# A change to a kernel

A Trainium2 kernel in raw Bass. Each change is traced through the code before it is run; then its result is given, and at the end why.

## The inputs

The reference program's inputs, by name, type and shape:

~~~text
L0_attn_x: float32 [2, 2048, 512]
L0_attn_conv_w: float32 [512, 1, 4]
L0_attn_conv_b: float32 [512]
L0_attn_xproj_w: float32 [160, 512]
L0_attn_dtproj_w: float32 [512, 128]
L0_attn_dtproj_b: float32 [512]
L0_attn_A_log: float32 [512, 16]
L0_attn_D_param: float32 [512]
L0_ffn_wg: float32 [512, 8]
L0_ffn_fc1_w: float32 [8, 512, 2048]
L0_ffn_fc1_b: float32 [8, 2048]
L0_ffn_fc2_w: float32 [8, 2048, 512]
L0_ffn_fc2_b: float32 [8, 512]
~~~

## The kernel

This version passes the check below. Parts that the changes do not touch are left out, as marked.

~~~python
from contextlib import ExitStack
import numpy as np
import concourse.bass as bass
from concourse import mybir
F32 = mybir.dt.float32
F32R = mybir.dt.float32r
I32 = mybir.dt.int32
ALU = mybir.AluOpType
ACT = mybir.ActivationFunctionType
AX = mybir.AxisListType.X
ds = bass.ds
P = 128
B, T, D = 2, 2048, 512
S = B * T
KT = D // P
N = 16
TAPS = 4
R = 128
E, HID = 8, 2048
CAP = 2 * S // E
CH = 512
NCH = S // CH
CPB = T // CH
TPC = CH // P
NT = S // P
TILES = CAP // P
QH = 512
NQ = HID // QH
HT = QH // P
HALO = TAPS - 1
EPS = 1e-5
TRASH = E * CAP
C_TAP, C_CONVB, C_DTB, C_ALOG = 0, TAPS, TAPS + 1, TAPS + 2
class Scratch:
    def __init__(self, nc):
        def dram(name, shape):
            return nc.dram_tensor(name, shape, F32).ap()
        self.xn = dram("xn_rows", (S, D))
        self.slots = dram("slot_table", (E * CAP + 2 * S, 2))
        self.y = dram("moe_rows", (S + CAP, D))
# ... lines 41 to 44 left out
def memory(nc, ctx):
    def sb(name, shape, dt=F32):
        return ctx.enter_context(nc.sbuf_tensor(name, shape, dt))
    def psum(name, shape):
        return ctx.enter_context(nc.psum_tensor(name, shape, F32))
    def sems(prefix, names):
        return {n: ctx.enter_context(nc.semaphore(prefix + n)) for n in names.split()}
    return sb, psum, sems
def apart(eng, sem):
    eng.sem_inc(sem, 1)
def front(nc, a, dr, keep):
    with ExitStack() as ctx:
        sb, psum, sems = memory(nc, ctx)
        ident, tri, ones = sb("f_ident", [P, P]), sb("f_tri", [P, P]), sb("f_ones", [P, P])
        wg = sb("wg_sb", [P, KT, E])
        xprojT = sb("xprojT_sb", [P, KT, R + 2 * N])
        dtprojT = sb("dtprojT_sb", [P, D])
# ... lines 62 to 65 left out
        vacant = sb("vacant_sb", [P, E, TILES, 2])
        filled = sb("filled_sb", [P, E, TILES, 2])
        xin = sb("xin_sb", [P, 2, TPC, D])
        xn = sb("xn_sb", [P, 2, TPC, D])
# ... lines 70 to 95 left out
        s_ = sems("f_", """early consts x_in0 x_in1 xn_out0 xn_out1 cleared stats moments power normed xT xT_copied
# ... lines 97 to 100 left out
        early = ((ident, "ident"), (wg, "wg"), (mhalf, "mhalf"))
# ... lines 102 to 113 left out
        def _(sp):
            for name, credits in (("xn_out0", 16), ("xn_out1", 16), ("delta_out", 16), ("u_out", 32)):
                sp.sem_inc(s_[name], credits)
            def load(ch, u):
                sp.wait_ge(s_["normed"], ch + 1)
                sp.dma_start(xin[:, u], a["x"][ds(ch, 1)].rearrange("o p j d -> p (o j) d")).then_inc(s_[f"x_in{u}"], 16)
            def store(ch, u):
                sp.wait_ge(s_["normed"], ch + 3)
                sp.dma_start(dr.xn[ds(ch * CH, CH)].rearrange("(j p) d -> p j d", p=P), xn[:, u]).then_inc(s_[f"xn_out{u}"], 16)
            for u in range(2):
                load(u, u)
            for name, group in (("early", early), ("consts", consts)):
                for dst, src in group:
                    sp.dma_start(dst[:], a[src]).then_inc(s_[name], 16)
# ... lines 128 to 135 left out
            sp.dma_start(dr.slots[0:TRASH].rearrange("(e p j) k -> p e j k", p=P, j=TILES), vacant[:]).then_inc(s_["defaults"], 16)
            for r in range(0, (S + CAP) // P, 8):
                sp.dma_start(dr.y[r * P:(r + 8) * P].rearrange("(r p) d -> p r d", p=P),
                             zeros[:].unsqueeze(1).to_broadcast([P, 8, D])).then_inc(s_["zeroed"], 16)
            def store_du(ch):
                sp.wait_ge(s_["delta"], 2 * ch + 3)
                apart(sp, s_["sp_at"])
                sp.dma_start(dr.delta[ds(ch, 1)].rearrange("o p k t -> p (o k) t"), ln[:]).then_inc(s_["delta_out"], 16)
                for n, h in enumerate(HALVES):
                    sp.wait_ge(s_["u_done"], 2 * ch + n + 2)
                    apart(sp, s_["sp_at"])
                    sp.dma_start(dr.u[ds(ch, 1), :, h].rearrange("o p k t -> p (o k) t"), u_now[:, h]).then_inc(s_["u_out"], 16)
# ... lines 148 to 150 left out
            sp.dma_start(filled[:], dr.slots[0:TRASH].rearrange("(e p j) k -> p e j k", p=P, j=TILES)).then_inc(s_["table"], 16)
            for ch in range(NCH - AHEAD, NCH):
                store_du(ch)
            sp.wait_ge(s_["zeroed"], 16 * ((S + CAP) // P // 8))
# ... lines 155 to 159 left out
        def _(pe):
            for name, credits in (("xT", KT + 1), ("lg", 1), ("proj", 1), ("dt", 1)):
                pe.sem_inc(s_[name], credits)
            pe.wait_ge(s_["early"], 16 * len(early))
            def turn(ch, u, i):
                pe.wait_ge(s_["normed"], ch + 3)
                for kt in range(KT):
                    pe.wait_ge(s_["xT_copied"], KT * ch + kt + 1)
                    for j in range(TPC):
                        mm = pe.transpose(pT[:, kt, j * P:(j + 1) * P], xn[:, u, j, kt * P:(kt + 1) * P], ident[:])
                    mm.then_inc(s_["xT"], 1)
            def logits_T(ch):
                pe.wait_ge(s_["xT_copied"], KT * ch + 2 * KT)
                pe.wait_ge(s_["lgT_copied"], ch + 1)
                for kt in range(KT):
                    mm = pe.matmul(pX[0:E, 0, :], wg[:, kt, :], xnT[:, ds(ch, 1), kt, HALO:], start=(kt == 0), stop=(kt == KT - 1))
                mm.then_inc(s_["lgT"], 1)
            def turn_logits(ch):
# ... lines 178 to 180 left out
                for j in range(TPC):
                    mm = pe.transpose(pX[:, 1, j * E:(j + 1) * E], lgT[:, j * P:(j + 1) * P], ident[0:E, 0:E])
                mm.then_inc(s_["lg"], 1)
# ... lines 184 to 197 left out
            for s in range(2):
                for k, w in enumerate((tri, ones)):
                    mm = pe.matmul(pC[:, s, k * NT * E:(k + 1) * NT * E], w[:], mask[s][:].rearrange("p t e -> p (t e)"), start=True, stop=True)
            mm.then_inc(s_["counted"], 1)
            def project(ch):
                pe.wait_ge(s_["bc_rows"], ch + 1)
                for kt in range(KT):
                    pe.wait_ge(s_["silu"], KT * ch + kt + 2)
                    xs = xnT[:, ds(ch, 1), kt, HALO:]
                    pe.matmul(pX[:, 0, :], xprojT[:, kt, 0:R], xs, start=(kt == 0), stop=(kt == KT - 1))
                    mm = pe.matmul(pX[0:2 * N, 1, :], xprojT[:, kt, R:R + 2 * N], xs, start=(kt == 0), stop=(kt == KT - 1))
                mm.then_inc(s_["proj"], 1)
            def widen_dt(ch):
                pe.wait_ge(s_["dtin"], ch + 1)
                for kt in range(KT):
                    pe.wait_ge(s_["dt_read"], KT * ch + kt + 1)
                    pe.matmul(pT[:, kt, :], dtprojT[:, kt * P:(kt + 1) * P], dtin[:], start=True, stop=True).then_inc(s_["dt"], 1)
# ... lines 215 to 218 left out
        def _(act):
            for name, credits in (("xT_copied", KT), ("lgT_copied", 1), ("lg_copied", 1), ("silu", 1), ("bc_rows", 1),
                                  ("dt_read", KT), ("bc_out", 16)):
                act.sem_inc(s_[name], credits)
            def copy_xT(ch):
                for kt in range(KT):
                    act.wait_ge(s_["xT"], KT * ch + KT + kt + 2)
                    act.activation(xnT[:, ds(ch, 1), kt, HALO:], pT[:, kt, :].unsqueeze(1), ACT.Copy)
                    act.activation(xnT[:, ds(ch + 1, 1), kt, 0:HALO], pT[:, kt, CH - HALO:].unsqueeze(1), ACT.Copy).then_inc(s_["xT_copied"], 1)
            def copy_lgT(ch):
                act.wait_ge(s_["lgT"], ch + 1)
                act.wait_ge(s_["lg"], ch + 1)
                act.activation(lgT[:], pX[0:E, 0, :], ACT.Copy).then_inc(s_["lgT_copied"], 1)
            def copy_lg(ch):
                act.wait_ge(s_["lg"], ch + 2)
                act.activation(logits[:, ds(TPC * ch, TPC), :], pX[:, 1, 0:TPC * E].rearrange("p (j e) -> p j e", e=E), ACT.Copy).then_inc(s_["lg_copied"], 1)
# ... lines 235 to 246 left out
            def silu(ch):
                for kt in range(KT):
                    act.wait_ge(s_["taps"], KT * (TAPS * ch + HALO) + kt + 1)
                    apart(act, s_["act_at"])
                    act.activation(xnT[:, ds(ch, 1), kt, HALO:], conv[:, kt, :].unsqueeze(1), ACT.Silu).then_inc(s_["silu"], 1)
            def copy_projection(ch):
                act.wait_ge(s_["proj"], ch + 2)
                act.wait_ge(s_["dt"], KT * ch + 1)
                act.activation(dtin[:], pX[:, 0, :], ACT.Copy).then_inc(s_["dtin"], 1)
                act.wait_ge(s_["bc_out"], 16 * ch + 16)
                act.activation(bcrows[:], pX[0:2 * N, 1, :], ACT.Copy).then_inc(s_["bc_rows"], 1)
            def softplus(ch):
                act.wait_ge(s_["soft"], 2 * ch + 2)
                for h in HALVES:
                    for kt in range(h.start, h.stop):
                        act.wait_ge(s_["dt"], KT * ch + kt + 2)
                        act.activation(z[:, kt, :], pT[:, kt, :], ACT.Identity, bias=chan[:, kt, C_DTB:C_DTB + 1]).then_inc(s_["dt_read"], 1)
# ... lines 264 to 270 left out
                for h in HALVES:
                    act.activation(ln[:, h], za[:, h], ACT.Ln, bias=1.0).then_inc(s_["lnz"], 1)
            def store_bc(ch):
                act.wait_ge(s_["bc_rows"], ch + 2)
                act.dma_start(dr.bc[ds(ch, 1)].rearrange("o n t -> n (o t)"), bcrows[:]).then_inc(s_["bc_out"], 16)
# ... lines 276 to 287 left out
        def _(pool):
            pool.sem_inc(s_["u_done"], 1)
            pool.wait_ge(s_["early"], 16 * len(early))
            def power(ch, i, u):
                pool.wait_ge(s_["moments"], ch + 1)
                apart(pool, s_["pool_at"])
                pool.tensor_copy(keep["mean"][:, ds(ch, 1), :], moments[:, u, :, 0].unsqueeze(1))
                pool.tensor_tensor(keep["rstd"][:, ds(ch, 1), :], moments[:, u, :, 1].unsqueeze(1), mhalf[:].unsqueeze(1), ALU.pow).then_inc(s_["power"], 1)
# ... lines 296 to 300 left out
            for ch in range(NCH):
# ... lines 302 to 307 left out
                pool.tensor_tensor(back[:, HALVES[0]], za[:, HALVES[0]], back[:, HALVES[0]], ALU.subtract).then_inc(s_["dropped"], 1)
# ... lines 309 to 313 left out
        def _(dve):
            dve.sem_inc(s_["normed"], 2)
            dve.sem_inc(s_["soft"], 2)
            dve.sem_inc(s_["delta"], 1)
            dve.memset(zeros[:], 0.0).then_inc(s_["cleared"], 1)
            def measure(ch, u, i):
# ... lines 320 to 330 left out
                dve.sem_inc(s_["moments"], 1)
            def norm(ch, u, i):
                dve.wait_ge(s_["power"], ch + 1)
                dve.wait_ge(s_[f"xn_out{u}"], 16 * i + 16)
                dve.wait_ge(s_["xT"], KT * ch + 1)
                for j in range(TPC):
                    op = dve.tensor_scalar(xn[:, u, j, :], xin[:, u, j, :], moments[:, u, j, 0:1], keep["rstd"][:].rearrange("p c j -> p (c j)")[:, ds(TPC * ch + j, 1)],
                                           ALU.subtract, ALU.mult)
# ... lines 339 to 348 left out
            def convolve(ch):
                dve.wait_ge(s_["silu"], KT * ch + 1)
                for k in range(TAPS):
                    for kt in range(KT):
                        x = xnT[:, ds(ch, 1), kt, HALO - k:HALO - k + CH]
                        c = conv[:, kt, :].unsqueeze(1)
                        tap = chan[:, kt, C_TAP + HALO - k:C_TAP + HALO - k + 1]
                        if k == 0:
                            op = dve.tensor_scalar(c, x, tap, chan[:, kt, C_CONVB:C_CONVB + 1], ALU.mult, ALU.add)
                        else:
                            dve.wait_ge(s_["taps"], KT * (TAPS * ch + k - 1) + kt + 1)
# ... lines 360 to 368 left out
            def wide(x):
                return x[:].unsqueeze(2).to_broadcast([P, NT, E])
            dve.wait_ge(s_["lg_copied"], NCH + 1)
            link(dve.tensor_reduce(c0[:], logits[:], AX, ALU.max))
            dve.tensor_tensor(rt[0][:], logits[:], wide(c0), ALU.subtract).then_inc(s_["shifted"], 1)
            dve.wait_ge(s_["exped"], 1)
            link(dve.tensor_reduce(c1[:], rt[1][:], AX, ALU.add))
            link(dve.reciprocal(c2[:], c1[:]))
            link(dve.tensor_tensor(rt[2][:], rt[1][:], wide(c2), ALU.mult))
            score = rt[2]
            for s in range(2):
                link(dve.tensor_reduce(best[s][:], score[:], AX, ALU.max))
                link(dve.tensor_tensor(rt[0][:], score[:], wide(best[s]), ALU.is_equal))
                link(dve.tensor_tensor(rt[0][:], rt[0][:], rev[:], ALU.mult))
                link(dve.tensor_reduce(pick[s][:], rt[0][:], AX, ALU.max))
                link(dve.tensor_tensor(mask[s][:], rev[:], wide(pick[s]), ALU.is_equal))
                if s == 0:
                    score = rt[3]
                    link(dve.scalar_tensor_tensor(out=score[:], in0=mask[0][:], scalar=-2.0, in1=rt[2][:], op0=ALU.mult, op1=ALU.add))
            dve.sem_inc(s_["masks"], 1)
            link(dve.tensor_tensor(c0[:], best[0][:], best[1][:], ALU.add))
            link(dve.tensor_scalar(c0[:], c0[:], 1e-9, None, ALU.max))
            link(dve.reciprocal(c1[:], c0[:]))
            for s in range(2):
                link(dve.tensor_tensor(entry[:, s, :, 1], best[s][:], c1[:], ALU.mult))
                link(dve.tensor_copy(entry[:, s, :, 0], tokens[:, 0, :]))
            dve.wait_ge(s_["counted"], 1)
            for s in range(2):
                link(dve.tensor_copy(tot[:], pC[:, s, NT * E:].rearrange("p (t e) -> p e t", e=E)))
                link(dve.tensor_tensor_scan(incl[s][:].rearrange("p e t -> p (e t)"), reset[:].rearrange("p e t -> p (e t)"),
                                            tot[:].rearrange("p e t -> p (e t)"), 0.0, ALU.mult, ALU.add))
                link(dve.tensor_tensor(excl[:], incl[s][:], tot[:], ALU.subtract))
                if s == 1:
                    link(dve.tensor_tensor(excl[:], excl[:], incl[0][:, :, NT - 1:NT].to_broadcast([P, E, NT]), ALU.add))
                link(dve.tensor_tensor(rt[0][:], pC[:, s, 0:NT * E].rearrange("p (t e) -> p t e", e=E), excl[:].rearrange("p e t -> p t e"), ALU.add))
                link(dve.tensor_tensor(rt[0][:], rt[0][:], mask[s][:], ALU.mult))
                link(dve.tensor_reduce(c0[:], rt[0][:], AX, ALU.add))
                link(dve.tensor_scalar(c1[:], pick[s][:], -float(CAP), float(E * CAP - 1), ALU.mult, ALU.add))
                link(dve.tensor_tensor(c1[:], c1[:], c0[:], ALU.add))
                link(dve.tensor_scalar(c2[:], c0[:], float(CAP), None, ALU.is_le))
                link(dve.tensor_tensor(c1[:], c1[:], tokens[:, 1 + s, :], ALU.subtract))
                link(dve.tensor_tensor(c1[:], c1[:], c2[:], ALU.mult))
                link(dve.tensor_tensor(c1[:], c1[:], tokens[:, 1 + s, :], ALU.add))
                link(dve.tensor_copy(place[:, s, :], c1[:]))
            dve.sem_inc(s_["placed"], 1)
            dve.wait_ge(s_["neg_a"], 1)
            link(dve.tensor_scalar(keep["neg_a"][:], keep["neg_a"][:], -1.0, None, ALU.mult))
            def soft(ch):
                for n, h in enumerate(HALVES):
                    dve.wait_ge(s_["expz"], 2 * ch + n + 1)
                    dve.wait_ge(s_["delta"], 2 * ch + 1)
                    dve.tensor_scalar(back[:, h], za[:, h], 1.0, -1.0, ALU.add, ALU.add).then_inc(s_["rounded"], 1)
                h = HALVES[1]
                dve.wait_ge(s_["rounded"], 2 * ch + 2)
                dve.tensor_tensor(back[:, h], za[:, h], back[:, h], ALU.subtract).then_inc(s_["dropped_dve"], 1)
                for h in HALVES[::-1]:
                    dve.wait_ge(s_["dropped" if h.start == 0 else "dropped_dve"], ch + 1)
                    dve.scalar_tensor_tensor(out=back[:, h], in0=z[:, h], scalar=0.0, in1=back[:, h], op0=ALU.max, op1=ALU.add).then_inc(s_["soft"], 1)
                dve.wait_ge(s_["soft"], 2 * ch + 4)
                for n, h in enumerate(HALVES):
                    dve.wait_ge(s_["lnz"], 2 * ch + n + 1)
                    dve.tensor_tensor(ln[:, h], ln[:, h], back[:, h], ALU.add).then_inc(s_["delta"], 1)
            for ch in range(1, AHEAD):
                convolve(ch)
            with dve.Fori(0, NCH - AHEAD) as ch:
                convolve(ch + AHEAD)
                soft(ch)
            for ch in range(NCH - AHEAD, NCH - 1):
                soft(ch)
            dve.wait_ge(s_["table"], 16)
            dve.tensor_copy(keep["add_row"][:, 0], vacant[:, 0, :, 0])
            dve.tensor_copy(keep["add_row"][:, 1:], filled[:, :, :, 0])
            dve.tensor_copy(keep["gate"][:], filled[:, :, :, 1])
            dve.tensor_scalar(keep["row"][:, E], vacant[:, 0, :, 0], float(S - 1), None, ALU.min)
            dve.tensor_scalar(keep["row"][:, 0:E], filled[:, :, :, 0], float(S - 1), None, ALU.min).then_inc(s_["indexed"], 1)
            soft(NCH - 1)
            dve.wait_ge(s_["indexed"], 1)
def main_loop(nc, a, dr, keep):
# ... lines 447 to 457 stand in the diff
        row_now = sb("row_now", [P, TILES], I32)
        add_now = sb("add_now", [P, TILES], I32)
        u, delta, s_acc = sb("u_sb", [P, KT, CH]), sb("delta_sb", [P, KT, CH]), sb("s_acc", [P, KT, CH])
        abuf = sb("a_sb", [P, 8, 2, CH])
        bbuf = sb("b_sb", [P, 2, 2, CH])
        bc = sb("bc_sb", [P, 2, 2, CH])
        state = sb("state", [P, N, KT])
        warm = sb("warm", [P, 2])
# ... lines 466 to 472 stand in the diff
        NH = 8 * NQ
        ON_POOL = (3, 7)
        PC = NH - len(ON_POOL) * NQ + 1
        PQ = 8 - len(ON_POOL)
        GC, GQ = NH - PC, len(ON_POOL)
        def on_pool(i, last):
            return i in ON_POOL and not (last and i == 7)
        def products(e, q, i):
            return PC * e + PQ * q + i + 1 - sum(g < i for g in ON_POOL)
        def pool_products(e, q, i):
            return GC * e + GQ * q + ON_POOL.index(i) + 1
        LATE = 7
        def chunks(eng, body):
            with eng.Fori(0, B) as b:
                with eng.Fori(0, CPB) as c:
                    body(b * CPB + c)
        def quarters(e, eng, quarter):
            quarter(e * NQ, 0, True, False)
            with eng.Fori(1, NQ - 1) as q:
                quarter(e * NQ + q, q, False, False)
            quarter(e * NQ + NQ - 1, NQ - 1, False, True)
        @block.sync
        def _(sp):
            sp.dma_start(ident[:], a["ident"]).then_inc(s_["ident"], 16)
            def chunk(e):
                def step_bc(q, k, first):
                    if k == 0:
                        sp.wait_ge(s_["product"], products(e - 1, NQ - 1, 5) + 4 if first else products(e, q - 1, 5) + 4)
                    elif k == 1 and first:
                        sp.wait_ge(s_["product"], PC * e + 4)
                    elif k == 1:
                        sp.wait_ge(s_["pool_product"], pool_products(e, q - 1, 7))
                    elif k == 2:
                        sp.wait_ge(s_["product"], products(e, q, 1) + 4)
                    else:
                        sp.wait_ge(s_["pool_product"], pool_products(e, q, 3))
                    n = q * 4 + k
# ... lines 510 to 519 stand in the diff
                def quarter(it, q, first, last):
                    weights(it, 0)
                    if first:
                        sp.wait_ge(s_["exp"], NH * e + 1)
                        sp.dma_start(delta[:], dr.delta[ds(e, 1)].rearrange("o p k t -> p (o k) t")).then_inc(s_["d_in"], 16)
                        load_u(0)
                    step_bc(q, 0, first)
                    if first:
                        load_u(1)
                        sp.wait_ge(s_["biased"], TILES * e + 1)
                        sp.dma_start(b2[:], a["fc2_b"][ds(e, 1)].to_broadcast([P, D])).then_inc(s_["b2_in"], 16)
                    weights(it, 1)
                    for k in range(1, 4):
                        step_bc(q, k, first)
                quarters(e, sp, quarter)
            chunks(sp, chunk)
        @block.tensor
        def _(pe):
# ... lines 538 to 548 stand in the diff
                    mm = pe.transpose(bank[:, kt * P:(kt + 1) * P], got[:, t % 4, kt * P:(kt + 1) * P], ident[:])
# ... lines 550 to 599 stand in the diff
                        act.wait_ge(s_["a_free"], 8 * it + i + 1)
                        for k in range(2):
                            kt = 2 * (i % 2) + k
                            col = q * 16 + (i // 2) * 4 + kt
                            op = act.activation(abuf[:, i, k, :], delta[:, kt, :], ACT.Exp,
                                                scale=keep["neg_a"][:].rearrange("p n k -> p (n k)")[:, ds(col, 1)])
                        op.then_inc(s_["exp"], 1)
                    tokens = first and not isinstance(e, int)
# ... lines 608 to 646 stand in the diff
                pool.tensor_copy(row_now[:], keep["row"][:, ds(e, 1), :].rearrange("p o j -> p (o j)")).then_inc(s_["staged"], 1)
            def gather(e, t):
                pool.wait_ge(s_["staged"], e + 1)
                pool.wait_ge(s_["x_turned"], TILES * e + t + 1)
                apart(pool, s_["pool_at"])
                pool.indirect_dma_start(got[:, t % 4, :], None, dr.xn, bass.IndirectOffsetOnAxis(ap=row_now[:, t:t + 1], axis=0)).then_inc(s_[f"x_got{t % 4}"], 16)
            def store_sum(e):
                for h in range(2):
                    pool.wait_ge(s_["a_free"], NH * e + 7 + h)
                    apart(pool, s_["pool_at"])
                    pool.dma_start(dr.s[ds(e, 1), :, 2 * h:2 * h + 2, :].rearrange("o p k t -> p (o k) t"),
                                   s_acc[:, 2 * h:2 * h + 2, :]).then_inc(s_["s_out"], 16)
            def stage_adds(e):
                pool.wait_ge(s_["acc_free"], 8 * NQ * e + 2)
                pool.tensor_copy(add_now[:], keep["add_row"][:, ds(e, 1), :].rearrange("p o j -> p (o j)")).then_inc(s_["add_staged"], 1)
                pool.wait_ge(s_["add_staged"], e + 1)
                apart(pool, s_["pool_at"])
            def add_tile(t):
                pool.indirect_dma_start(dr.y, bass.IndirectOffsetOnAxis(ap=add_now[:, t:t + 1], axis=0), part[:, t, :], None,
                                        compute_op=ALU.add).then_inc(s_[f"added{t // 4}"], 16)
            ADDS = {1: (0, 1), 2: (2, 3), 3: (4,), 4: (5, 6), 5: (7,)}
            GATHERS = {1: (0, 1), 2: (2,), 3: (3,), 5: (4, 5), 6: (6,), 7: (7,)}
            stage_rows(0)
            for t in range(TILES):
# ... lines 671 to 684 stand in the diff
                            pool.wait_ge(s_[f"u_in{i}"], 16 * e + 16)
                        if i % 2 == 0:
                            pool.wait_ge(s_[f"bc_in{m % 2}"], 16 * (2 * it + m // 2) + 16)
# ... lines 688 to 695 stand in the diff
                            multiply_c(it, i - 1)
                        if first:
                            if i == 1:
                                store_sum(e)
                                stage_adds(e)
                            for t in ADDS.get(i, ()):
                                add_tile(t)
                        if last:
                            if i == 0:
                                stage_rows(e + 1)
                            for t in GATHERS.get(i, ()):
                                gather(e + 1, t)
                quarters(e, pool, quarter)
            chunks(pool, chunk)
            pool.tensor_copy(add_now[:], keep["add_row"][:, NCH, :]).then_inc(s_["add_staged"], 1)
            pool.wait_ge(s_["add_staged"], NCH + 1)
            for t in range(TILES):
                pool.wait_ge(s_["acc_free"], 8 * NQ * NCH - 8 + t + 3)
                add_tile(t)
            store_sum(NCH)
            pool.wait_ge(s_["s_out"], 32 * (NCH + 1))
            for g in range(2):
                pool.wait_ge(s_[f"added{g}"], 64 * (NCH + 1))
        @block.vector
        def _(dve):
            dve.memset(warm[:], 0.0).then_inc(s_["cleared"], 1)
# ... lines 722 to 741 stand in the diff
                        if t % 4 == 0:
                            dve.wait_ge(s_[f"added{t // 4}"], 64 * e + 64)
                            dve.wait_ge(s_["b2_in"], 16 * e + 16)
                        dve.tensor_scalar(part[:, t, :], b2[:], gate, None, ALU.mult).then_inc(s_["biased"], 1)
                        dve.wait_ge(s_["biased"], TILES * e + t + 2)
                    dve.wait_ge(s_["l2"], 8 * it + t + 2)
                    dve.scalar_tensor_tensor(out=part[:, t, :], in0=pacc[:, t % 3, :], scalar=gate, in1=part[:, t, :],
                                             op0=ALU.mult, op1=ALU.add).then_inc(s_["acc_free"], 1)
                def sum_up(q, i, first, last):
                    if first and i < 2:
                        return
                    if on_pool(i, last):
                        dve.wait_ge(s_["pool_product"], pool_products(e, q, i))
                    else:
                        dve.wait_ge(s_["product"], products(e, q, i) + 4)
                    acc = s_acc[:, 2 * (i % 2):2 * (i % 2) + 2, :]
                    if first and i < 4:
                        if i == 2:
                            dve.wait_ge(s_["s_out"], 32 * e + 32)
                        dve.tensor_tensor(acc, abuf[:, i - 2], abuf[:, i], ALU.add).then_inc(s_["a_free"], 1 if i == 2 else 3)
                    else:
                        dve.tensor_tensor(acc, acc, abuf[:, i], ALU.add).then_inc(s_["a_free"], 1)
                def quarter(it, q, first, last):
                    st = state[:].rearrange("p n k -> p (n k)")
                    def carry(i):
                        dve.wait_ge(s_["scan"], 8 * it + i + 3)
                        apart(dve, s_["dve_at"])
                        col = q * 16 + (i // 2) * 4 + 2 * (i % 2)
                        dve.tensor_copy(st[:, ds(col, 2)].unsqueeze(2), abuf[:, i, :, CH - 1:CH]).then_inc(s_["carried"], 1)
                    for s in range(16):
                        i, hs = s // 2, 8 * it + s // 2
                        m, kt0 = i // 2, 2 * (i % 2)
                        if s % 2 == 0:
                            dve.wait_ge(s_["exp"], hs + 2)
                            dve.wait_ge(s_["bmul"], hs + 3)
                            for k in range(2):
                                col = q * 16 + m * 4 + kt0 + k
                                op = dve.tensor_tensor_scan(abuf[:, i, k, :], abuf[:, i, k, :], bbuf[:, i % 2, k, :],
                                                            st[:, ds(col, 1)], ALU.mult, ALU.add)
# ... lines 781 to 788 stand in the diff
                            if i > 0:
# ... lines 790 to 803 stand in the diff
                            dve.tensor_tensor(abuf[:, i], abuf[:, i], bc[:, m % 2, 1:2, :].to_broadcast([P, 2, CH]), ALU.mult).then_inc(s_["product"], 1)
                    if last:
                        sum_up(q, 7, False, True)
                quarters(e, dve, quarter)
            with dve.Fori(0, B) as b:
                dve.memset(state[:], 0.0).then_inc(s_["kept"], 1)
                dve.wait_ge(s_["kept"], b + 1)
                apart(dve, s_["dve_at"])
                with dve.Fori(0, CPB) as c:
                    chunk(b * CPB + c)
def tail(nc, a, dr, keep, out):
    with ExitStack() as ctx:
        sb, psum, sems = memory(nc, ctx)
        TPP = 2
        RING = 4
        PC, NP = TPP * P, NT // TPP
        ident = sb("t_ident", [P, P])
        d_row = sb("t_D", [P, D])
        sT = sb("t_sT", [P, RING, KT, PC])
        y, x = sb("t_y", [P, RING, TPP, D]), sb("t_x", [P, RING, TPP, D])
        g, o = sb("t_g", [P, RING, TPP, D]), sb("t_o", [P, RING, TPP, D])
        ps = psum("t_s", [P, RING, TPP, D])
        rings = " ".join(f"in{u} out{u}" for u in range(RING))
        s_ = sems("t_", f"consts {rings} turned silu xn skip whole gated sum")
        block = ctx.enter_context(nc.Block())
        def over_rings(eng, body):
            with eng.Fori(0, NP // RING) as i:
                for u in range(RING):
                    body(RING * i + u, i, u)
        @block.sync
        def _(sp):
            for u in range(RING):
                sp.sem_inc(s_[f"out{u}"], 16)
            sp.dma_start(ident[:], a["ident"]).then_inc(s_["consts"], 16)
            sp.dma_start(d_row[:], a["D"].to_broadcast([P, D])).then_inc(s_["consts"], 16)
            def load(c, half, p, u):
                sp.wait_ge(s_["sum"], p + 1)
                sp.dma_start(x[:, u], a["x"][ds(c, 1), :, TPP * half:TPP * (half + 1), :].rearrange("o p j d -> p (o j) d")).then_inc(s_[f"in{u}"], 16)
                sp.dma_start(sT[:, u], dr.s[ds(c + 1, 1), :, :, PC * half:PC * (half + 1)].rearrange("o p k t -> p (o k) t")).then_inc(s_[f"in{u}"], 16)
                sp.dma_start(y[:, u], dr.y[ds(p * PC, PC)].rearrange("(j p) d -> p j d", p=P)).then_inc(s_[f"in{u}"], 16)
            def store(p, u):
                sp.wait_ge(s_["sum"], p + RING + 1)
                sp.dma_start(out[ds(p, 1)].rearrange("o (j p) d -> p (o j) d", p=P), o[:, u]).then_inc(s_[f"out{u}"], 16)
            for u in range(RING):
                load(u // 2, u % 2, u, u)
            with sp.Fori(1, NP // RING) as i:
                for u in range(RING):
                    store(RING * i + u - RING, u)
                    load(RING // 2 * i + u // 2, u % 2, RING * i + u, u)
            for u in range(RING):
                store(NP - RING + u, u)
            for u in range(RING):
                sp.wait_ge(s_[f"out{u}"], 16 * NP // RING + 16)
        @block.tensor
        def _(pe):
            pe.wait_ge(s_["consts"], 32)
            def turn(p, i, u):
                pe.wait_ge(s_[f"in{u}"], 48 * i + 48)
                pe.wait_ge(s_["whole"], p + 1)
                for j in range(TPP):
                    for kt in range(KT):
                        mm = pe.transpose(ps[:, u, j, kt * P:(kt + 1) * P], sT[:, u, kt, j * P:(j + 1) * P], ident[:])
                mm.then_inc(s_["turned"], 1)
            over_rings(pe, turn)
        @block.scalar
        def _(act):
            def silu(p, i, u):
                act.wait_ge(s_[f"in{u}"], 48 * i + 48)
                act.wait_ge(s_["gated"], p + 1)
                act.activation(g[:, u], y[:, u], ACT.Silu).then_inc(s_["silu"], 1)
            over_rings(act, silu)
        @block.gpsimd
        def _(pool):
            pool.wait_ge(s_["consts"], 32)
            def skip(p, i, u):
                pool.wait_ge(s_["xn"], p + 1)
                pool.tensor_tensor(o[:, u], o[:, u], d_row[:].unsqueeze(1).to_broadcast([P, TPP, D]), ALU.mult).then_inc(s_["skip"], 1)
            over_rings(pool, skip)
        @block.vector
        def _(dve):
            for name in ("whole", "gated", "sum"):
                dve.sem_inc(s_[name], RING)
            def normalise(p, i, u):
                dve.wait_ge(s_[f"in{u}"], 48 * i + 48)
                dve.wait_ge(s_[f"out{u}"], 16 * i + 16)
                for j in range(TPP):
                    mean, rstd = (keep[k][:].rearrange("p c j -> p (c j)")[:, ds(TPP * p + j, 1)] for k in ("mean", "rstd"))
                    op = dve.tensor_scalar(o[:, u, j, :], x[:, u, j, :], mean, rstd, ALU.subtract, ALU.mult)
# ... lines 892 to 910 left out
def build(nc, a, out):
    dr = Scratch(nc)
    with ExitStack() as ctx:
        sb, _, _ = memory(nc, ctx)
        keep = {
# ... lines 916 to 919 left out
            "row": sb("row_keep", [P, E + 1, TILES], I32),
            "add_row": sb("add_row_keep", [P, E + 1, TILES], I32),
            "gate": sb("gate_keep", [P, E, TILES]),
# ... lines 923 to 926 left out
def lay_out(i):
    def per_channel(x):
        return x.reshape(KT, P, -1).transpose(1, 0, 2)
    chan = np.concatenate([per_channel(x) for x in (
        i["L0_attn_conv_w"].reshape(D, TAPS), i["L0_attn_conv_b"], i["L0_attn_dtproj_b"], i["L0_attn_A_log"])], axis=2)
    w1 = i["L0_ffn_fc1_w"].reshape(E, KT, P, NQ, QH).transpose(0, 3, 2, 1, 4)
    w2 = i["L0_ffn_fc2_w"].reshape(E, NQ, HT, P, D).transpose(0, 1, 3, 2, 4)
    return {
        "x": i["L0_attn_x"].reshape(NCH, TPC, P, D).transpose(0, 2, 1, 3),
        "chan": chan,
        "D": i["L0_attn_D_param"].reshape(1, D),
# ... lines 938 to 940 left out
        "w1": w1.reshape(E * NQ, P, KT * QH),
        "w2": w2.reshape(E * NQ, P, HT * D),
# ... lines 943 to 945 left out
def constants():
    f = np.float32
    token = (np.arange(NT)[None, :] * P + np.arange(P)[:, None]).astype(f)
    slot = np.arange(CAP).reshape(P, TILES)
    vacant = np.zeros((P, E, TILES, 2), f)
# ... lines 951 to 953 left out
    return {
        "ident": np.eye(P, dtype=f),
# ... lines 956 to 963 left out
def kernel(**inputs):
# ... lines 965 to 974 left out
    out = nc.dram_tensor("out", (NT // 2, 2 * P, D), F32, kind="ExternalOutput").ap()
    build(nc, aps, out)
    r = run_bass_kernel_spmd(nc, [arrays], core_ids=[0])
    return np.asarray(r.results[0]["out"]).reshape(B, T, D)
~~~

## The check

Each version is built for the chip and then run in the instruction-level simulator with its race detector on. The run must end, and the outputs must be finite and agree with the reference within bounds. A version can fail by a data race, a semaphore race, a deadlock, NaN or inf, wrong values, a read of memory that it has not written, or a refusal by the build. The simulator fills memory that was never written with NaN and refuses most reads of bytes that still belong to an earlier tile. The race detector takes semaphore waits and drains, with what follows from them, as order. Queue order serves between TensorE's matmuls and transposes, except in the row-tile case below; on another engine it does not order a compute instruction's write after an earlier compute instruction's read, whatever the distance. It also counts as data races, when nothing orders them, two engines on one PSUM bank and 32-partition quadrant, reads included; two matmuls from different row tiles of one tiling mode into one bank and quadrant; and two Pool instructions in which different Q7 cores both read or both write the same 16 partitions, the cores being counted from each operand's start partition. A wait on an engine's compute instruction covers its earlier compute instructions. Most reads of SBUF or PSUM bytes last written under another tensor's name are refused, padding included.

## Change 1, to the kernel above

~~~diff
--- before.py
+++ after.py
@@ -447,11 +447,9 @@
     with ExitStack() as ctx:
         sb, psum, sems = memory(nc, ctx)
         ident = sb("m_ident", [P, P])
-        raw = sb("w_raw", [P, KT * QH])
-        w1h, w1l = sb("w1h", [P, KT, QH], F32R), sb("w1l", [P, KT, QH], F32R)
-        w2h, w2l = sb("w2h", [P, HT, D], F32R), sb("w2l", [P, HT, D], F32R)
-        xTh, xTl = sb("xTh", [P, KT, CAP], F32R), sb("xTl", [P, KT, CAP], F32R)
-        hh, hl = sb("hh", [P, 2, HT, 512], F32R), sb("hl", [P, 2, HT, 512], F32R)
+        w1, w2 = sb("w1_sb", [P, KT, QH]), sb("w2_sb", [P, HT, D])
+        xT = sb("xT_moe", [P, KT, CAP])
+        hid = sb("hid", [P, 2, HT, 512])
         part = sb("part", [P, TILES, D])
         b2 = sb("b2_sb", [P, D])
         got = sb("got", [P, 4, D])
@@ -466,7 +464,7 @@
         ph = psum("ph", [P, 4, 512])
         pacc = psum("pacc", [P, 3, D])
         ptr = psum("ptr", [P, 512])
-        s_ = sems("m_", """ident raw_in w_hi w_lo x_got0 x_got1 x_got2 x_got3 x_turned x_hi x_lo l1 gelu h_free l2
+        s_ = sems("m_", """ident w1_in w2_in x_got0 x_got1 x_got2 x_got3 x_turned x_kept l1 gelu l2
             acc_free exp a_free bmul scan carried product pool_product kept bc_in0 bc_in1 d_in u_in0 u_in1 s_out
             b2_in staged add_staged added0 added1 cleared biased pe_at act_at dve_at pool_at""")
         block = ctx.enter_context(nc.Block())
@@ -510,10 +508,14 @@
                     src = dr.bc[ds(e, 1)].rearrange("o (w n) t -> n (o w) t", w=2)[ds(n, 1)]
                     sp.dma_start(bc[:, k % 2], src.to_broadcast([P, 2, CH])).then_inc(s_[f"bc_in{k % 2}"], 16)
                 def weights(it, which):
-                    sp.wait_ge(s_["w_lo"], 2 * it + which + 1)
-                    sp.wait_ge(s_["w_hi"], 2 * it + which + 1)
-                    src = a["w1" if which == 0 else "w2"][ds(it, 1)].rearrange("o p f -> p (o f)")
-                    sp.dma_start(raw[:], src).then_inc(s_["raw_in"], 16)
+                    if which == 0:
+                        sp.wait_ge(s_["l1"], 8 * it + 1)
+                        src = a["w1"][ds(it, 1)].rearrange("o p f -> p (o f)")
+                        sp.dma_start(w1[:].rearrange("p k f -> p (k f)"), src).then_inc(s_["w1_in"], 16)
+                    else:
+                        sp.wait_ge(s_["l2"], 8 * it + 1)
+                        src = a["w2"][ds(it, 1)].rearrange("o p f -> p (o f)")
+                        sp.dma_start(w2[:].rearrange("p k f -> p (k f)"), src).then_inc(s_["w2_in"], 16)
                 def load_u(h):
                     sp.wait_ge(s_["bmul"], NH * e + 1 + h)
                     sp.dma_start(u[:, 2 * h:2 * h + 2], dr.u[ds(e, 1), :, 2 * h:2 * h + 2, :].rearrange("o p k t -> p (o k) t")).then_inc(s_[f"u_in{h}"], 16)
@@ -538,11 +540,6 @@
             for name, credits in (("x_turned", 4), ("l1", 1), ("l2", 1)):
                 pe.sem_inc(s_[name], credits)
             pe.wait_ge(s_["ident"], 16)
-            def three(out, stat, mov, start, stop):
-                (sh, sl), (mh, ml) = stat, mov
-                pe.matmul(out, sl, mh, start=start, stop=False)
-                pe.matmul(out, sh, ml, start=False, stop=False)
-                return pe.matmul(out, sh, mh, start=False, stop=stop)
             def turn(e, t, bank):
                 pe.wait_ge(s_[f"x_got{t % 4}"], 16 * (2 * e + t // 4) + 16)
                 for kt in range(KT):
@@ -550,50 +547,42 @@
                 mm.then_inc(s_["x_turned"], 1)
             for t in range(TILES):
                 if t >= 4:
-                    pe.wait_ge(s_["x_lo"], t - 4 + 3)
+                    pe.wait_ge(s_["x_kept"], t - 4 + 1)
                 turn(0, t, ph[:, t % 4, :])
-            pe.wait_ge(s_["x_lo"], TILES + 2)
             def chunk(e):
                 def quarter(it, q, first, last):
-                    pe.wait_ge(s_["w_lo"], 2 * it + 2)
+                    pe.wait_ge(s_["w1_in"], 16 * it + 16)
                     for g in range(2):
                         if first:
-                            pe.wait_ge(s_["x_lo"], TILES * e + 4 * g + 6)
+                            pe.wait_ge(s_["x_kept"], TILES * e + 4 * g + 4)
                         for j in range(HT):
-                            pe.wait_ge(s_["h_free"], 8 * it + 4 * g + j + 1)
+                            pe.wait_ge(s_["gelu"], 8 * it + 4 * g + j + 1)
                             for kt in range(KT):
-                                w = (w1h[:, kt, j * P:(j + 1) * P], w1l[:, kt, j * P:(j + 1) * P])
-                                x = (xTh[:, kt, g * 512:(g + 1) * 512], xTl[:, kt, g * 512:(g + 1) * 512])
-                                mm = three(ph[:, j, :], w, x, kt == 0, kt == KT - 1)
+                                mm = pe.matmul(ph[:, j, :], w1[:, kt, j * P:(j + 1) * P], xT[:, kt, g * 512:(g + 1) * 512],
+                                               start=(kt == 0), stop=(kt == KT - 1))
                             mm.then_inc(s_["l1"], 1)
-                    pe.wait_ge(s_["w_lo"], 2 * it + 3)
+                    pe.wait_ge(s_["w2_in"], 16 * it + 16)
                     for t in range(TILES):
                         g, c = t // 4, (t % 4) * P
-                        pe.wait_ge(s_["h_free"], 8 * it + 4 * g + 8)
+                        pe.wait_ge(s_["gelu"], 8 * it + 4 * g + 8)
                         if t != 2:
                             pe.wait_ge(s_["acc_free"], 8 * it + (t if t > 2 else t + 1))
                         for j in range(HT):
-                            mm = three(pacc[:, t % 3, :], (hh[:, g, j, c:c + P], hl[:, g, j, c:c + P]),
-                                       (w2h[:, j, :], w2l[:, j, :]), j == 0, j == HT - 1)
+                            mm = pe.matmul(pacc[:, t % 3, :], hid[:, g, j, c:c + P], w2[:, j, :], start=(j == 0), stop=(j == HT - 1))
                         mm.then_inc(s_["l2"], 1)
                         if last:
-                            pe.wait_ge(s_["x_lo"], TILES * (e + 1) + t + 2)
+                            pe.wait_ge(s_["x_kept"], TILES * (e + 1) + t)
                             turn(e + 1, t, ptr[:])
                 quarters(e, pe, quarter)
             chunks(pe, chunk)
         @block.scalar
         def _(act):
-            act.sem_inc(s_["w_hi"], 1)
             act.sem_inc(s_["exp"], 1)
+            act.sem_inc(s_["gelu"], 4)
             act.wait_ge(s_["cleared"], 1)
-            def split_x(e, t, bank):
+            def keep_x(e, t, bank):
                 act.wait_ge(s_["x_turned"], TILES * e + t + 5)
-                act.activation(xTh[:, :, t * P:(t + 1) * P], bank.rearrange("p (k s) -> p k s", k=KT), ACT.Copy).then_inc(s_["x_hi"], 1)
-            def split_w(it, which):
-                hi = w1h if which == 0 else w2h
-                act.wait_ge(s_["raw_in"], 16 * (2 * it + which) + 16)
-                act.wait_ge(s_["l1" if which == 0 else "l2"], 8 * it + 1)
-                act.activation(hi[:].rearrange("p k f -> p (k f)"), raw[:], ACT.Copy).then_inc(s_["w_hi"], 1)
+                act.activation(xT[:, :, t * P:(t + 1) * P], bank.rearrange("p (k s) -> p k s", k=KT), ACT.Copy).then_inc(s_["x_kept"], 1)
             def chunk(e):
                 def quarter(it, q, first, last):
                     def exp(i):
@@ -608,39 +597,31 @@
                     lag = 3 if tokens else 0
                     for i in range(LATE + lag):
                         if tokens and i < TILES:
-                            split_x(e, i, ptr[:])
+                            keep_x(e, i, ptr[:])
                         if first and i == lag:
                             act.wait_ge(s_["d_in"], 16 * e + 16)
                         if i >= lag:
                             exp(i - lag)
-                        if i == 3 and not (first and isinstance(e, int)):
-                            split_w(it, 0)
                     act.activation(warm[:, 1:2], warm[:, 0:1], ACT.Gelu)
                     for g in range(2):
                         for j in range(HT):
                             act.wait_ge(s_["l1"], 8 * it + 4 * g + j + 2)
                             apart(act, s_["act_at"])
                             bias = keep["b1"][:, ds(4 * it + j, 1)]
-                            act.activation(hh[:, g, j, :], ph[:, j, :], ACT.Gelu, bias=bias)
-                            act.activation(ph[:, j, :], ph[:, j, :], ACT.Gelu, bias=bias).then_inc(s_["gelu"], 1)
-                            if g == 0 and j == 1:
-                                split_w(it, 1)
+                            act.activation(hid[:, g, j, :], ph[:, j, :], ACT.Gelu, bias=bias).then_inc(s_["gelu"], 1)
                         if g == 0:
                             for i in range(LATE, 8):
                                 exp(i)
                 quarters(e, act, quarter)
             for t in range(TILES):
-                split_x(0, t, ph[:, t % 4, :])
-                if t == 3:
-                    split_w(0, 0)
+                keep_x(0, t, ph[:, t % 4, :])
             chunk(0)
             with act.Fori(1, NCH) as e:
                 chunk(e)
             for t in range(TILES):
-                split_x(NCH, t, ptr[:])
+                keep_x(NCH, t, ptr[:])
         @block.gpsimd
         def _(pool):
-            pool.sem_inc(s_["w_lo"], 1)
             pool.sem_inc(s_["bmul"], 2)
             def stage_rows(e):
                 pool.wait_ge(s_["x_turned"], TILES * e + 4)
@@ -671,14 +652,9 @@
                 gather(0, t)
             def chunk(e):
                 def quarter(it, q, first, last):
-                    def low(which):
-                        hi, lo = ((w1h, w1l), (w2h, w2l))[which]
-                        pool.wait_ge(s_["w_hi"], 2 * it + which + 2)
-                        pool.tensor_tensor(lo[:].rearrange("p k f -> p (k f)"), raw[:], hi[:].rearrange("p k f -> p (k f)").bitcast(F32), ALU.subtract).then_inc(s_["w_lo"], 1)
                     def multiply_c(it, i):
                         pool.wait_ge(s_["carried"], 8 * it + i + 1)
                         pool.tensor_tensor(abuf[:, i], abuf[:, i], bc[:, i // 2 % 2, 1:2, :].to_broadcast([P, 2, CH]), ALU.mult).then_inc(s_["pool_product"], 1)
-                    low(0)
                     for i in range(8):
                         m = i // 2
                         if first and i < 2:
@@ -688,8 +664,6 @@
                         pool.wait_ge(s_["scan"], 8 * it + i + 1)
                         h = 2 * (i % 2)
                         pool.tensor_tensor(bbuf[:, i % 2], u[:, h:h + 2, :], bc[:, m % 2, 0:1, :].to_broadcast([P, 2, CH]), ALU.mult).then_inc(s_["bmul"], 1)
-                        if i == 2:
-                            low(1)
                         if i == 0 and not first:
                             multiply_c(it - 1, 7)
                         if i > 0 and on_pool(i - 1, last):
@@ -722,20 +696,10 @@
             dve.memset(part[:], 0.0).then_inc(s_["cleared"], 1)
             dve.memset(s_acc[:], 0.0).then_inc(s_["cleared"], 1)
             dve.wait_ge(s_["cleared"], 3)
-            for name, credits in (("x_lo", 2), ("h_free", 4), ("acc_free", 2), ("a_free", 8), ("scan", 2),
+            for name, credits in (("acc_free", 2), ("a_free", 8), ("scan", 2),
                                   ("product", 4), ("biased", 1)):
                 dve.sem_inc(s_[name], credits)
-            def low_x(e, t, bank):
-                dve.wait_ge(s_["x_hi"], TILES * e + t + 1)
-                dve.tensor_tensor(xTl[:, :, t * P:(t + 1) * P], bank.rearrange("p (k s) -> p k s", k=KT),
-                                  xTh[:, :, t * P:(t + 1) * P].bitcast(F32), ALU.subtract).then_inc(s_["x_lo"], 1)
-            for t in range(TILES):
-                low_x(0, t, ph[:, t % 4, :])
             def chunk(e):
-                def low_h(it, s):
-                    g, j = s // 4, s % 4
-                    dve.wait_ge(s_["gelu"], 8 * it + s + 1)
-                    dve.tensor_tensor(hl[:, g, j, :], ph[:, j, :], hh[:, g, j, :].bitcast(F32), ALU.subtract).then_inc(s_["h_free"], 1)
                 def add_part(it, t, first):
                     gate = keep["gate"][:].rearrange("p e j -> p (e j)")[:, ds(8 * e + t, 1)]
                     if first:
@@ -781,8 +745,6 @@
                             op.then_inc(s_["scan"], 1)
                             if on_pool(i, last):
                                 carry(i)
-                        if last and s >= 8:
-                            low_x(e + 1, s - 8, ptr[:])
                         if s % 2 == 0:
                             if s >= 8:
                                 add_part(it, s - 8, first)
@@ -790,14 +752,10 @@
                                 sum_up(q, i - 1, first, last)
                             elif not first:
                                 sum_up(q - 1, 7, False, False)
-                            if s < 8:
-                                low_h(it, s)
                         else:
                             if not on_pool(i, last):
                                 carry(i)
-                            if s < 8:
-                                low_h(it, s)
-                            else:
+                            if s >= 8:
                                 add_part(it, s - 8, first)
                         if s % 2 == 1 and not on_pool(i, last):
                             dve.wait_ge(s_["carried"], hs + 1)
~~~

### Trace

1. Hunks in order.
 - SBUF declarations: raw, w1h/w1l, w2h/w2l, xTh/xTl and hh/hl (F32R) go; w1, w2, xT and hid come, all F32.
 - Semaphores: raw_in, w_hi, w_lo, x_hi, x_lo and h_free go; w1_in, w2_in and x_kept come; gelu stays.
 - sync: `weights` loads w1 after l1 and w2 after l2, directly.
 - tensor: `three` goes and single matmuls come. Waits move to x_kept, gelu, w1_in and w2_in. `pe.wait_ge(s_["x_lo"], TILES + 2)` before `chunk` is removed.
 - scalar: `split_x` becomes `keep_x`, `split_w` goes, Gelu no longer rewrites ph, and gelu gets 4 credits.
 - gpsimd: `low` goes, with the w_lo credit.
 - vector: `low_x` and `low_h` go, with the x_lo and h_free credits.

2. Declarations. Per partition, w1 and w2 are 4*512*4 = 8192 bytes each, xT is 4*1024*4 = 16384, hid is 2*4*512*4 = 16384: 49152 in all. The removed set was 8192 + 4*8192 + 2*16384 + 2*16384 = 106496. Space shrinks, so no sum is needed. The printed uses of the removed names are all deleted too.

3. Operands. `pe.matmul(ph[:, j, :], w1[:, kt, ...128], xT[:, kt, ...512])` has 128 stationary columns, a 512-column moving operand and an output of 512 fp32, exactly one 2 KiB bank. `hid[:, g, j, c:c + P]` against `w2[:, j, :]` has the same shape. Both operands are F32 in SBUF, and each group starts at index 0 and stops at index 3. These shapes are legal.

4. Does the w1 load overwrite weights in use? For it=0, `l1 >= 1` is met by the PE credit. For it=1 it needs 9 = 1 + 8, so all eight L1 groups of quarter 0 have completed. For it=31 it needs 249 = 1 + 31*8. The w2 load counts the same way on l2. PE reads w1 after `w1_in >= 16*it+16`. The second load is issued only after L1 of the earlier quarter, which itself needed the full 16, so two w1 loads are never in flight on that semaphore. w1 and w2 are closed by these two pairs.

5. Is a gelu count off by the 4 credits? At it=0, g=0, j=0..3, PE needs 1..4, met by credits. At g=1, j=0 it needs 5, the first real Gelu, which has read ph[0]. At it=1, g=0, j=0 it needs 9: 4 credits plus 5 Gelus, so g=1, j=0 of quarter 0 has read ph[0]. L2 at t=0 needs 8 (four Gelus, all of g=0); t=4 needs 12 (all eight). In the last quarter, it=31, L2 t=4 needs 260 = 4 + 256. The counts are right for buffers last used by a Gelu.

6. hid reuse. Gelu of quarter it+1 waits for an l1 increment of that quarter. PE issues it after L2 of quarter it, and the check lets a wait on a compute instruction cover the engine's earlier compute instructions. So the old hid readers are finished, and this holds.

7. x_kept has no credits. `keep_x(0, t)` brings it to 8, and chunk e's tokens bring it to 8(e+1). In the last quarter of chunk 0, `turn(1, t, ptr[:])` waits for 8 + t: at t=0, 8, already there; at t=1, 9, which is keep_x(1,0); at t=7, 15, which is keep_x(1,6). So ptr is rewritten only after its single reader. The L1 reads of xT in chunk 1 wait for 12 at g=0 (tiles 0..3) and 16 at g=1 (tiles 4..7). The counts are correct for xT.

8. Can the turning chain in the last quarter lock? L2 t=7 comes after turn(e+1,6), which needs keep_x(e+1,5). ACT reaches that after exp(1), which needs a_free from `sum_up(q,1)` at DVE s=4. DVE asks for L2 t=7 only at s=15. Before exp(0), ACT waits for d_in. SP issues that load after `weights(it,0)`, whose l1 increments have already happened, and after all the exps of the finished chunk. Pool's gather 7 at i=7 needs turn 3, hence L2 t=3 and the add_part at s=8. No cycle appears.

9. Now the removed wait before `chunk`. What did it cover? With 2 credits, `x_lo >= TILES + 2` = 10 meant that all eight low_x(0,t) had finished, so every prologue read of ph was over. What replaces it? The prologue turns tiles 0..3 into ph[0..3], then tiles 4..7 into the same banks. The waits at t=4..7 are `x_kept >= t - 4 + 1`, i.e. 1, 2, 3, 4. They prove that keep_x(0,0..3) have read the banks, and prove nothing about keep_x(0,4..7).

10. Continuing on PE into it=0 of `chunk(e)` with e=0:
 - `pe.wait_ge(s_["w1_in"], 16*it + 16)`: the w1 DMA waited only for the l1 credit. It carries no order from ACT's keep_x.
 - g=0 and first: `x_kept >= TILES*e + 4*g + 4` = 4, already established at t=7.
 - j=0: `gelu >= 1`, met by the 4 credits, which ACT adds at its start, before any keep_x.
 - Then `pe.matmul(ph[:, 0, :], ..., start=True)` writes ph[0].
 
 ph[0] holds the transpose of tile 4. Its reader is `keep_x(0, 4, ph[:, 0, :])`, which waits for `x_turned >= 9` (4 credits + turns 0..4) and so may run any time after turn 4. Does anything order that read before the matmul? The x_kept increment from keep_x(0,4) takes the count to 5, and PE has asked only for 4. The first wait that asks for more is `x_kept >= 8` at g=1, after four L1 groups have been issued. The same gap exists at j=1,2,3 against keep_x(0,5..7), whose gelu waits are 2..4, again all credits.

11. Could the reverse direction order them? ACT's keep_x(0,4) waits only for x_turned, which PE increments at the transpose, before the matmul. So neither happens before the other. These are two engines on the same bytes, bank and all four quadrants of ph[0]. The Trainium skill's PSUM page says the hardware does not arbitrate such accesses. The long w1 load may separate them in time, but that is no semaphore order for this pair.

12. Is the fault repeated later? For e >= 1 the turned tiles go to ptr, while L1 uses ph, whose last readers are Gelus covered in step 5. The gap is only in chunk 0.

13. Remaining removals. Pool's low waits served only w1h/w2h, w1l/w2l and raw; Pool's other operands keep their scan, u_in, bc_in and carried waits in the printed lines. DVE no longer reads ph or ptr, and its pacc reads remain behind l2 and acc_free. Some neighbouring lines of the vector section are not printed and are not relied on.

14. Weighing. No build refusal or cycle was found. The steady-state counts hold. The fault is in the first L1 pass: the matmul write of ph[0] is unordered with keep_x(0,4)'s read, on every schedule in the detector's sense of order, since no wait connects them. Wrong tokens in tiles 4..7 would be a possible consequence, but the unordered pair is met first. The forecast is a data race in PSUM.

Verdict before the run: it fails with a data race (chance of passing: 4 in 100).

### Result

The version failed with a data race.

~~~text
PsumBankConflict: PSUM bank conflict (core 0): PE WRITE(ph) and the earlier Activation READ(ph) both use PSUM bank 0, partitions 0-31, and nothing orders them: the earlier instruction is Activation instruction #230 and engine PE is only synchronized with Activation instructions through #229.
Prior Instruction I-2398 : ACT Activation wait:S[m_x_turned]>=9 out=[dt.float32@xT_moe_set+512:[[4096, 128], [1024, 4], [1, 128]]] in=[dt.float32@ph_set:[[2048, 128], [1, 512]], 0, 1, 0] func=ActivationFunctionType.Copy  update:S[m_x_kept]++1
Current Instruction I-1959 :  PE Matmult wait:S[m_gelu]>=R[PE_tmp_1956] out=[dt.float32@ph_set:[[2048, 128], [1, 512]]] in=[dt.float32@xT_moe_set:[[4096, 128], [1, 512]], dt.float32@w1_sb_set:[[2048, 128], [1, 128]]] start_tensor_calc=True stop_tensor_calc=False tile_size=(128, 128) tile_position=(0, 0) 
~~~

## Trying a fix

Step 10 found it: PE's matmul I-1959 writes `ph` bank 0 while only `m_gelu` credits admit it, unordered with I-2398, `keep_x(0, 4)`, ACT instruction #230; PE knows ACT through #229. The repair must prove all eight prologue reads once, so it belongs before `chunk`.

~~~diff
--- before.py
+++ after.py
@@ -550,4 +550,5 @@
                     pe.wait_ge(s_["x_kept"], t - 4 + 1)
                 turn(0, t, ph[:, t % 4, :])
+            pe.wait_ge(s_["x_kept"], TILES)
             def chunk(e):
                 def quarter(it, q, first, last):
~~~

`x_kept` has no credits, so 8 means `keep_x(0, 0)` to `keep_x(0, 7)` have all read `ph`; the four banks are closed together. ACT runs these before `chunk(0)` and they need only `x_turned`, which PE has already supplied, so no cycle forms. Later chunks turn into `ptr`, whose waits count correctly. The remaining risk is a second fault hidden behind this one, perhaps touching left-out lines; the recounted steady state makes that unlikely. Chance of passing: 88 in 100.

The patched version passed the check.

The run confirms that `pe.wait_ge(s_["x_kept"], TILES)` cures the race in the simulator; the patched version was not run on a chip. "only `m_gelu` credits admit it" is too narrow: `w1_in` and `x_kept >= 4` precede the matmul too, though neither orders it after `keep_x(0, 4)`. "The repair must prove all eight prologue reads once" is too strict: in chunk 0, a wait for `x_kept >= j + 5` before the first L1 write of bank `j` would also order each pair. The single wait also holds the first three L1 groups behind copies of banks that they do not write.

## Why change 1 failed

PE may rewrite a PSUM bank in the quadrants that another engine has read only once semaphore waits or drains, with what follows from them, cover its last reader. Before the change, the `x_lo` wait did this for both readers: `low_x` itself waited for ACT's copy through `x_hi`.

A chip is exposed too (not run): the Trainium skill's "PSUM — Partial Sum Buffer" says such an overlap raises `PSUM_COLLISION` and mostly returns wrong data. Even without overlap, a late copy would read L1 sums.

The trace in hindsight. Step 10 decided it, with step 9 supplying what the removed wait had covered. The pass of the patched version, one line longer, bears out for the simulator what steps 4 to 8 concluded on weight reloads, gelu credits, reuse of `hid`, the `ptr` counts and the possible lock. Step 13 is wrong that some of the neighbouring vector lines are not printed: those of `main_loop` all stand in the code or in the diff. It is also loose on `acc_free`: the DVE reads of `pacc` wait for `l2`, and they raise `acc_free`, which PE waits for before it rewrites the bank. Neither point changes the verdict.

To carry over. When a change removes or replaces a wait, list the accesses that it ordered and check that each pair that still exists is ordered by some other wait or drain, or in another way that the check takes as order. Look especially where a prologue fills the same PSUM banks twice before the main loop reuses them under credit-fed waits.
